# A change to a kernel

A Trainium2 kernel in raw Bass. Each change is traced through the code before it is run; then its result is given, and at the end why.

## The inputs

The reference program's inputs, by name, type and shape:

~~~text
x: float32 [32, 32, 256]
cond_2048: float32 [32, 256]
L0_cond_W_ih: float32 [256, 768]
L0_cond_W_hh: float32 [256, 768]
L0_cond_b_ih: float32 [768]
L0_cond_b_hh: float32 [768]
L0_ffn_w_router: float32 [256, 128]
L0_ffn_w_gate: float32 [256, 1024]
L0_ffn_w_up: float32 [256, 1024]
L0_ffn_w_down: float32 [128, 256]
L0_ffn_amplitudes: float32 [128, 8, 2]
L0_ffn_expert_scale: float32 [128]
L0_ffn_shared_w_gate: float32 [256, 256]
L0_ffn_shared_w_up: float32 [256, 256]
L0_ffn_shared_w_down: float32 [256, 256]
~~~

## The kernel

This version passes the check below. Parts that the changes do not touch are left out, as marked.

~~~python
from contextlib import ExitStack
import concourse.bass as bass
from concourse import mybir
F32 = mybir.dt.float32
F32R = mybir.dt.float32r
BF16 = mybir.dt.bfloat16
ALU = mybir.AluOpType
ACT = mybir.ActivationFunctionType
B, T, D = 32, 32, 256
P = 128
Q = 32
NJ = P // Q
FJ = D // NJ
KB = D // P
TC = P // B
NC = T // TC
E, K, I = 128, 8, 128
TOPK, EPS = 4, 1e-8
UW = 256
NU = K * I // UW + 1
NB = 3
LOWEST, HIGHEST = -3.0e38, 3.0e38
HN, R, Z, IN = 0, FJ, 2 * FJ, 3 * FJ
WARM = 10
SKEW = 2
EARLY = [4, 5, 6, 7, 10, 11, 14, 15, 18, 19, 22, 23, 26, 27, 30, 31]
EARLY_PAIRS = [[0], [1], [2], [3], [4, 5], [6, 7]]
TURN_PAIR = {0: 2, 2: 4, 3: 6}
KEEP_PAIR_SCALAR = {0: 2}
KEEP_PAIR_VECTOR = {2: 4, 3: 6}
HI_AT = [(0, 0), (0, 0), (0, 2), (2, 4), (4, 6), (6, 8), (8, 10)]
LO_VECTOR_AT = [[], [], [], [2], [4], [5], [8]]
LO_POOL_AT = [[], [], [0], [1], [3], [6], [7], [9]]
NE = len(EARLY)
def build(nc, x, cond, w_ih, w_hh, b_ih, b_hh, w_router, w_gate, w_up, w_down, amplitudes, expert_scale,
          sw_gate, sw_up, sw_down, out):
    with ExitStack() as ctx:
        def sb(name, shape, dt=F32):
            return ctx.enter_context(nc.sbuf_tensor(name, shape, dt))
        def bank(name):
            return ctx.enter_context(nc.psum_tensor(name, [P, 512], F32))
        def sem(name):
            return ctx.enter_context(nc.semaphore(name))
# ... lines 44 to 46 left out
        whi = sb("whi", [P, KB, 2, UW * NU], F32R)
        wlo = sb("wlo", [P, KB, 2, UW * NU], F32R)
        rraw = sb("rraw", [P, KB, E])
        wrouter = sb("wrouter", [P, KB, 2, E], F32R)
        draw = sb("draw", [P, 3, D])
        dhi_w = sb("dhi_w", [P, 3, D], F32R)
        dlo_w = sb("dlo_w", [P, 3, D], F32R)
# ... lines 54 to 73 left out
        hThi = sb("hThi", [P, 3, KB, B, TC], F32R)
        hTlo = sb("hTlo", [P, 3, KB, B, TC], F32R)
# ... lines 76 to 81 left out
        sc_out = sb("sc_out", [P, FJ, 2])
        th = sb("th", [P, 2, UW])
        p1 = sb("p1", [P, 2, UW])
        q = sb("q", [P, 2, K * I])
        shared = sb("shared", [P, 2, 2 * I])
        lx = sb("lx", [P, E + TOPK])
        v8 = sb("v8", [P, 8])
        keys = sb("keys", [P, 8])
        negmax = sb("negmax", [P, 1])
        ex = sb("ex", [P, E])
        exsum = sb("exsum", [P, 1])
        marked = sb("marked", [P, E + TOPK])
        em = sb("em", [P, E])
        sum4 = sb("sum4", [P, 1])
        den = sb("den", [P, 1])
        rec = sb("rec", [P, 1])
        emT = sb("emT", [P, P])
        coef = sb("coef", [P, 2, K])
        qc = sb("qc", [P, K * I])
        half = sb("half", [P, 4 * I])
        quarter = sb("quarter", [P, 2 * I])
        mixed = sb("mixed", [P, I])
        dhi = sb("dhi", [P, 2, 3, P], F32R)
        dlo = sb("dlo", [P, 2, 3, P], F32R)
        ot = sb("ot", [P, 2, D])
        gates = [bank("gates0"), bank("gates1")]
        unit_bank = [bank(f"unit{n}") for n in range(NB)]
        route = bank("route")
        turned = bank("turned")
        down = bank("down")
        LOGITS, EMT, COEF = slice(0, 2 * E), slice(2 * E, 3 * E), slice(3 * E, 3 * E + K)
        last_turned, last_down = gates[1], gates[0]
        early_bank = unit_bank + [turned, down]
        scaled_up = qc[:, 0:2 * UW].rearrange("p (n c) -> p n c", n=2)
        ld_bias = sem("ld_bias")
        ld_wih = [sem(f"ld_wih{s}") for s in range(KB)]
        ld_whh = sem("ld_whh")
        ld_h0 = sem("ld_h0")
        ld_x_first = sem("ld_x_first")
        ld_x = [sem(f"ld_x{pair}") for pair in range(NC // 2)]
        ld_mix = sem("ld_mix")
        ld_routed = [sem(f"ld_routed{pair}") for pair in range(2)]
        ld_shared = sem("ld_shared")
# ... lines 125 to 156 left out
        hTlo_ready = sem("hTlo_ready")
        logits_ready = sem("logits_ready")
        unit_ready = sem("unit_ready")
        th_ready = sem("th_ready")
        p1_ready = sem("p1_ready")
        q_ready = sem("q_ready")
        topk_step = sem("topk_step")
        ex_ready = sem("ex_ready")
        emT_turned = sem("emT_turned")
        emT_ready = sem("emT_ready")
        coef_psum = sem("coef_psum")
        coef_ready = sem("coef_ready")
        pool_mix = sem("pool_mix")
        turned_ready = sem("turned_ready")
        up_scaled = sem("up_scaled")
        dhi_ready = sem("dhi_ready")
        dlo_ready = sem("dlo_ready")
        dlo_last = sem("dlo_last")
        down_ready = sem("down_ready")
        out_ready = sem("out_ready")
        stored = [sem("stored0"), sem("stored1")]
        TOPK_STEPS = 7
        MIX_STEPS = 5
        PIECES = [(u, s) for u in range(NU) for s in range(KB)]
        LO_VECTOR = sum(LO_VECTOR_AT, [])
        LO_POOL = sum(LO_POOL_AT, [])
        LAST = NC - 1
        block = ctx.enter_context(nc.Block())
        def pairs(w):
            return w.rearrange("(p s) n -> p s n", s=KB)
        def natural(tile, columns):
            return tile[:, columns].rearrange("p (c s) -> p c s", s=KB)
        def by_block(tile, a):
            return tile[:, :, a].rearrange("p (s c) -> p c s", s=KB)
        def unit_order(p):
            return list(range(NU)) if p < NC - 1 else [NU - 1] + list(range(NU - 1))
        def load_x(queue, c0, c1):
            for c in range(c0, c1):
                queue.dma_start(xtok[:, c, :], x.rearrange("b (c t) d -> b c t d", t=TC)[:, c]).then_inc(ld_x[c // 2] if c else ld_x_first, 16)
        def x_block(t, s):
            return xT[:, t // TC, s, B * (t % TC):B * (t % TC + 1)]
        @block.sync
        def _(sp):
            load_x(sp, 0, 1)
            for s in range(KB):
                sp.dma_start(wih[:, s, :], pairs(w_ih)[:, s, :]).then_inc(ld_wih[s], 16)
            sp.dma_start(whh[:, :, 0:D], pairs(w_hh)[:, :, 2 * D:3 * D]).then_inc(ld_whh, 16)
            sp.dma_start(whh[:, :, D:3 * D], pairs(w_hh)[:, :, 0:2 * D]).then_inc(ld_whh, 16)
            sp.wait_ge(ld_wih[0], 16)
            load_x(sp, 2, NC)
            sp.dma_start(rraw[:, :, :], pairs(w_router)).then_inc(ld_router, 16)
            for pair in range(2):
                cols = slice(2 * UW * pair, 2 * UW * (pair + 1))
                for a, w in enumerate((w_gate, w_up)):
                    sp.dma_start(wraw[:, :, a, cols], pairs(w)[:, :, cols])\
                        .then_inc(ld_routed[pair], 16)
            for a, w in enumerate((sw_gate, sw_up)):
                sp.dma_start(wraw[:, :, a, K * I:K * I + 2 * I], pairs(w))\
                    .then_inc(ld_shared, 16)
            sp.dma_start(amp[:, :, :], amplitudes).then_inc(ld_mix, 16)
            sp.dma_start(scale_e[:, :], expert_scale.rearrange("(e o) -> e o", o=1)).then_inc(ld_mix, 16)
            sp.dma_start(draw[:, 0, :], w_down).then_inc(ld_down, 16)
            sp.dma_start(draw[:, 1:3, :], sw_down.rearrange("(s p) n -> p s n", p=P)).then_inc(ld_down, 16)
            def store(p):
                sp.wait_ge(out_ready, p + 1)
                sp.dma_start(out.rearrange("b (c t) d -> c b t d", t=TC)[p], ot[:, p % 2, :])\
                    .then_inc(stored[p % 2], 16)
            for p in range(NC):
                store(p)
            for parity in range(2):
                sp.wait_ge(stored[parity], 16 * (NC // 2))
        @block.gpsimd
        def _(pool):
# ... lines 230 to 238 left out
            def halves(t):
                c, k = t // TC, t % TC
                pool.wait_ge(hT_ready, t + 2)
                if k == 0 and c >= 3:
                    pool.wait_ge(unit_ready, NU * (c - 2))
                pool.tensor_copy(hThi[:, c % 3, :, :, k], hT[:, c % 2, :, k, :]).then_inc(hThi_ready, 1)
                pool.wait_ge(hThi_ready, t + 1)
                pool.tensor_tensor(hTlo[:, c % 3, :, :, k], hT[:, c % 2, :, k, :],
                                   hThi[:, c % 3, :, :, k].bitcast(F32), ALU.subtract).then_inc(hTlo_ready, 1)
            def scale_basis(p, part):
                if part == 0:
                    pool.wait_ge(coef_ready, p + 1)
                pool.wait_ge(q_ready, NU * p + 2 * (part + 1))
                ks, cols = slice(K // 2 * part, K // 2 * (part + 1)), slice(K // 2 * I * part, K // 2 * I * (part + 1))
                pool.tensor_tensor(qc[:, cols].rearrange("p (k i) -> p k i", i=I),
                                   q[:, p % 2, cols].rearrange("p (k i) -> p k i", i=I),
                                   coef[:, p % 2, ks].rearrange("p (k o) -> p k o", o=1).to_broadcast([P, K // 2, I]),
                                   ALU.mult).then_inc(pool_mix, 1)
            def add_basis(p):
                pool.wait_ge(pool_mix, MIX_STEPS * p + 2)
                pool.tensor_tensor(half[:, :], qc[:, 0:4 * I], qc[:, 4 * I:8 * I], ALU.add).then_inc(pool_mix, 1)
                pool.wait_ge(pool_mix, MIX_STEPS * p + 3)
                pool.tensor_tensor(quarter[:, :], half[:, 0:2 * I], half[:, 2 * I:4 * I], ALU.add)\
                    .then_inc(pool_mix, 1)
                pool.wait_ge(pool_mix, MIX_STEPS * p + 4)
                if p >= 1:
                    pool.wait_ge(turned_ready, p)
                pool.tensor_tensor(mixed[:, :], quarter[:, 0:I], quarter[:, I:2 * I], ALU.add)\
                    .then_inc(pool_mix, 1)
            def lo_piece(i):
                u, s = PIECES[i]
                cols = slice(UW * u, UW * (u + 1))
                pool.wait_ge(w_hi, i + 2)
                for a in range(2):
                    last = pool.tensor_tensor(wlo[:, s, a, cols], wraw[:, s, a, cols], whi[:, s, a, cols].bitcast(F32),
                                              ALU.subtract)
                last.then_inc(w_lo_pool, 1)
            def lo_down():
                pool.wait_ge(w_hi, len(PIECES) + 2)
                for a in range(3):
                    last = pool.tensor_tensor(dlo_w[:, a, :], draw[:, a, :], dhi_w[:, a, :].bitcast(F32), ALU.subtract)
                last.then_inc(w_lo_pool, 1)
            def mixing(f):
                p, k = f // TC, f % TC
                if p >= 0 and k == 3:
                    scale_basis(p, 0)
                if p >= 1 and k == 0:
                    scale_basis(p - 1, 1)
                    add_basis(p - 1)
# ... lines 288 to 301 left out
            scaled = q[:, LAST % 2, :]
            pool.wait_ge(q_ready, NU * LAST + 3)
            pool.tensor_tensor(half[:, 0:2 * I], scaled[:, 0:2 * I], scaled[:, 2 * I:4 * I], ALU.add)\
                .then_inc(tail_mix, 1)
            pool.wait_ge(tail_mix, 1)
            pool.wait_ge(q_ready, NU * LAST + 4)
            pool.tensor_tensor(quarter[:, :], half[:, 0:2 * I], scaled[:, 4 * I:6 * I], ALU.add).then_inc(tail_mix, 1)
        @block.scalar
        def _(act):
            for name, dst in ((b_ih, bi4), (b_hh, bh4)):
                act.dma_start(dst[:, :, :], name.rearrange("(g j c) -> j g c", g=3, j=NJ)).then_inc(ld_bias, 16)
            for j in range(NJ):
                act.dma_start(h0[Q * j:Q * (j + 1), :], cond[:, FJ * j:FJ * (j + 1)]).then_inc(ld_h0, 16)
            load_x(act, 1, 2)
            def keep_bias():
                act.wait_ge(bias_raised, 1)
                act.activation(bias[:, :], down[:, 0:4 * FJ], ACT.Copy).then_inc(bias_ready, 1)
            def load_gates(t):
                if t == 2:
                    act.wait_ge(bias_ready, 1)
                if t == EARLY[0]:
                    act.wait_ge(early_hn, 1)
                if t in EARLY:
                    act.wait_ge(early_ready, EARLY.index(t) // 2 + 1)
                act.activation(gates[t % 2][:, 0:4 * FJ], early[:, EARLY.index(t), :] if t in EARLY else bias[:, :],
                               ACT.Copy).then_inc(gates_loaded, 1)
            def keep_x_pair(c):
                act.wait_ge(x_raised, c + 2)
                act.activation(xT[:, c:c + 2, :, :].rearrange("p c s (t b) -> p (c s) t b", t=TC),
                               route[:, 0:4 * P].rearrange("p (a b t) -> p a t b", a=2 * KB, t=TC), ACT.Copy)\
                    .then_inc(x_pair_turned, 1)
            def tanh_rz(t):
                act.wait_ge(gates_ready, t + 1)
                act.activation(trz[:, :], gates[t % 2][:, R:R + 2 * FJ], ACT.Tanh, scale=0.5).then_inc(rz_ready, 1)
                act.wait_ge(rz_ready, t + 1)
                act.activation(by_block(sc_mul, 1), natural(trz, slice(FJ, 2 * FJ)), ACT.Copy, bias=0.5, scale=-0.5)\
                    .then_inc(omz_ready, 1)
            def tanh_n(t):
                act.wait_ge(pre_ready, t + 1)
                act.activation(by_block(sc_add, 0), natural(pre, slice(0, FJ)), ACT.Tanh).then_inc(n_ready, 1)
            def hi_router():
                act.wait_ge(ld_router, 16)
                act.activation(wrouter[:, :, 0, :], rraw[:, :, :], ACT.Copy).then_inc(w_hi, 1)
            def hi_pieces(first, end):
                for u, s in PIECES[first:end]:
                    cols = slice(UW * u, UW * (u + 1))
                    act.wait_ge(ld_routed[u // 2] if u < NU - 1 else ld_shared, 16 * 2)
                    act.activation(whi[:, s, :, cols], wraw[:, s, :, cols], ACT.Copy).then_inc(w_hi, 1)
            def hi_down():
                act.wait_ge(ld_down, 32)
                act.activation(dhi_w[:, :, :], draw[:, :, :], ACT.Copy).then_inc(w_hi, 1)
            def tanh_gate(n):
                act.wait_ge(unit_ready, n + 1)
                if n >= 2:
                    act.wait_ge(p1_ready, n - 1)
                act.activation(th[:, n % 2, :], unit_bank[n % NB][:, 0:UW], ACT.Tanh, scale=0.5)\
                    .then_inc(th_ready, 1)
            def softmax_exp(p):
                act.wait_ge(topk_step, TOPK_STEPS * p + 3)
                act.activation(ex[:, :], lx[:, 0:E], ACT.Exp, bias=negmax[:, :], accum_out=exsum[:, :])\
                    .then_inc(ex_ready, 1)
            def copy_emT(p):
                act.wait_ge(emT_turned, p + 1)
                act.activation(emT[:, :], route[:, EMT], ACT.Copy).then_inc(emT_ready, 1)
            def scale_up(u):
                n = NU * LAST + 1 + u
                act.wait_ge(unit_ready, n + 1)
                if u == 0:
                    act.wait_ge(coef_ready, NC)
                    act.wait_ge(pool_mix, MIX_STEPS * (LAST - 1) + 3)
                if u >= 2:
                    act.wait_ge(q_ready, n - 1)
                for k in range(2):
                    last = act.activation(scaled_up[:, u % 2, I * k:I * (k + 1)],
                                          unit_bank[n % NB][:, UW + I * k:UW + I * (k + 1)], ACT.Copy,
                                          scale=coef[:, LAST % 2, 2 * u + k:2 * u + k + 1])
                last.then_inc(up_scaled, 1)
            def hi_turned(p, source, parts, step):
                act.wait_ge(turned_ready, step)
                if p >= 2:
                    act.wait_ge(down_ready, p - 1)
                act.activation(dhi[:, p % 2, parts, :], source[:, 0:3 * P].rearrange("p (a b) -> p a b", a=3)[:, parts],
                               ACT.Copy).then_inc(dhi_ready, 1)
            def prepare(t):
                if t + 2 < T:
                    load_gates(t + 2)
                if t == 1:
                    hi_router()
                if t in KEEP_PAIR_SCALAR:
                    keep_x_pair(KEEP_PAIR_SCALAR[t])
                if t < len(HI_AT):
                    hi_pieces(*HI_AT[t])
            def slot(f):
                p, k = f // TC, f % TC
                if p < 0:
                    return
                if k == 0:
                    if p >= 1:
                        tanh_gate(NU * p - 1)
                elif k == 1:
                    softmax_exp(p)
                    tanh_gate(NU * p)
                elif k == 2:
                    tanh_gate(NU * p + 1)
                    copy_emT(p)
                    if p >= 1:
                        hi_turned(p - 1, turned, slice(0, 3), p)
                elif k == 3:
                    tanh_gate(NU * p + 2)
                    tanh_gate(NU * p + 3)
                    if p == 0:
                        hi_down()
            keep_bias()
            for c in range(NC):
                for k in range(TC):
                    t = TC * c + k
                    tanh_rz(t)
                    tanh_n(t)
                    prepare(t)
                    slot(t - TC - SKEW)
            for f in range(T - TC - SKEW, TC * LAST):
                slot(f)
            tanh_gate(NU * LAST - 1)
            softmax_exp(LAST)
            tanh_gate(NU * LAST)
            copy_emT(LAST)
            for u in range(NU - 1):
                scale_up(u)
                tanh_gate(NU * LAST + 1 + u)
                if u == 0:
                    hi_turned(LAST, last_turned, slice(1, 3), LAST)
                if u == 1:
                    hi_turned(LAST - 1, turned, slice(0, 3), LAST + 1)
            hi_turned(LAST, last_turned, slice(0, 1), LAST + 2)
        @block.tensor
        def _(pe):
            def spread_bias(dst, fresh):
                for j in range(NJ):
                    last = pe.matmul(dst[Q * j:Q * (j + 1), 0:4 * FJ], pick4[:, j, :], bsum[:, :],
                                     start=fresh, stop=True, skip_group_check=True)
                return last
            def turn_x(c, dst, half):
                pe.wait_ge(ld_x_first if c == 0 else ld_x[c // 2], 16 if c < 2 else 32)
                for s in range(KB):
                    last = pe.transpose(dst[:, 2 * P * half + P * s:2 * P * half + P * (s + 1)],
                                        xtok[:, c, :].rearrange("p (f s) -> p s f", s=KB)[:, s, :], ident[:, :])
                last.then_inc(x_raised, 1)
            def wait_x(t):
                c = t // TC
                if c < 2:
                    pe.wait_ge(x_turned, c + 1)
                elif c < 4:
                    pe.wait_ge(x_pair_turned, 1)
                else:
                    pe.wait_ge(x_turned, c // 2 + 1)
# ... lines 457 to 469 left out
            def early_x_pair(n):
# ... lines 471 to 475 left out
                for a, t in enumerate(EARLY[2 * n:2 * n + 2]):
                    wait_x(t)
                    for s in range(KB):
                        for j in range(NJ):
                            last = pe.matmul(dst[Q * j:Q * (j + 1), 4 * FJ * a + R:4 * FJ * (a + 1)], x_block(t, s),
                                             wih[:, s, :].rearrange("p (g j c) -> p j g c", g=3, j=NJ)[:, j],
                                             start=(s == 0), stop=(s == KB - 1), skip_group_check=True)
                last.then_inc(early_raised, 1)
            def turn_x_pair(c):
                wait_x(TC * (c - 1))
                turn_x(c, route, 0)
                turn_x(c + 1, route, 1)
            def h_part(t):
# ... lines 489 to 494 left out
                for s in range(KB):
                    for j in range(NJ):
                        st = hT0[:, B * s:B * (s + 1)] if t == 0 else hT[:, (t - 1) // TC % 2, s, (t - 1) % TC, :]
                        last = pe.matmul(g[Q * j:Q * (j + 1), HN:HN + 3 * FJ], st,
                                         whh[:, s, :].rearrange("p (g j c) -> p j g c", g=3, j=NJ)[:, j],
                                         start=False, stop=(s == KB - 1), skip_group_check=True)
                last.then_inc(gates_ready, 1)
            def wait_low(u, s):
                i = PIECES.index((u, s))
                if i in LO_VECTOR:
                    pe.wait_ge(w_lo, LO_VECTOR.index(i) + 2)
                else:
                    pe.wait_ge(w_lo_pool, LO_POOL.index(i) + 1)
            def three(dst, p, u, blocks):
                cols = slice(UW * u, UW * (u + 1))
                for s in blocks:
                    if p == 0:
                        pe.wait_ge(w_hi, PIECES.index((u, s)) + 2)
                    for n, (st, w) in enumerate(((hThi, whi), (hTlo, whi), (hThi, wlo))):
                        if p == 0 and n == 2:
                            wait_low(u, s)
                        last = pe.matmul(dst, st[:, p % 3, s, :, :].rearrange("p b t -> p (b t)"), w[:, s, :, cols],
                                         start=(s == 0 and n == 0), stop=(s == KB - 1 and n == 2))
                return last
            def logits(p):
# ... lines 520 to 524 left out
                for s in range(KB):
                    pe.matmul(route[:, LOGITS], hThi[:, p % 3, s, :, :].rearrange("p b t -> p (b t)"),
                              wrouter[:, s, :, :].rearrange("p a e -> p (a e)"),
                              start=(s == 0), stop=False, skip_group_check=True)
                pe.wait_ge(hTlo_ready, TC * (p + 1))
                for s in range(KB):
                    last = pe.matmul(route[:, 0:E], hTlo[:, p % 3, s, :, :].rearrange("p b t -> p (b t)"),
                                     wrouter[:, s, 0, :], start=False, stop=(s == KB - 1), skip_group_check=True)
                last.then_inc(logits_ready, 1)
            def unit(n, blocks):
                p = n // NU
                u = unit_order(p)[n % NU]
                if 0 in blocks:
                    if n >= NB:
                        pe.wait_ge(q_ready, n - NB + 1)
                    else:
                        pe.wait_ge(early_ready, 1 + max(i for i in range(NE // 2) if i % len(early_bank) == n))
                last = three(unit_bank[n % NB][:, :].rearrange("p (g n) -> p g n", g=2), p, u, blocks)
                if KB - 1 in blocks:
                    last.then_inc(unit_ready, 1)
            def turn_em(p):
                pe.wait_ge(topk_step, TOPK_STEPS * p + 5)
                pe.transpose(route[:, EMT], em[:, :], ident[:, :]).then_inc(emT_turned, 1)
            def coefficients(p):
                if p == 0:
                    pe.wait_ge(mix_step, 6)
                pe.wait_ge(emT_ready, p + 1)
                pe.matmul(route[:, COEF], emT[:, :], mix[:, :], start=True, stop=True).then_inc(coef_psum, 1)
            def turn_hidden(p):
                pe.wait_ge(q_ready, NU * (p + 1))
                pe.wait_ge(pool_mix, MIX_STEPS * (p + 1))
                if p >= 1:
                    pe.wait_ge(dlo_ready, p)
                else:
                    pe.wait_ge(early_ready, NE // 2)
                pe.transpose(turned[:, 0:P], mixed[:, :], ident[:, :])
                pe.transpose(turned[:, P:2 * P], shared[:, p % 2, 0:P], ident[:, :])
                pe.transpose(turned[:, 2 * P:3 * P], shared[:, p % 2, P:2 * P], ident[:, :]).then_inc(turned_ready, 1)
            def project(p):
                if p == 0:
                    pe.wait_ge(w_lo_pool, len(LO_POOL) + 1)
                pe.wait_ge(dlo_ready, p + 1)
                if p >= 1:
                    pe.wait_ge(out_ready, p)
                for a in range(3):
                    for n, (st, w) in enumerate(((dhi, dhi_w), (dhi, dlo_w), (dlo, dhi_w))):
                        last = pe.matmul(down[:, 0:D], st[:, p % 2, a, :], w[:, a, :],
                                         start=(a == 0 and n == 0), stop=(a == 2 and n == 2))
                last.then_inc(down_ready, 1)
            def last_shared_turned():
                pe.wait_ge(q_ready, NU * LAST + 1)
                for a in range(1, 3):
                    last = pe.transpose(last_turned[:, P * a:P * (a + 1)], shared[:, LAST % 2, P * (a - 1):P * a],
                                        ident[:, :])
                last.then_inc(turned_ready, 1)
            def last_shared_projected():
                pe.wait_ge(dlo_last, 1)
                for a in range(1, 3):
                    for n, (st, w) in enumerate(((dhi, dhi_w), (dhi, dlo_w), (dlo, dhi_w))):
                        pe.matmul(last_down[:, 0:D], st[:, LAST % 2, a, :], w[:, a, :],
                                  start=(a == 1 and n == 0), stop=False, skip_group_check=True)
            def last_mixed_turned():
                pe.wait_ge(tail_mix, 2)
                for n, part in enumerate((quarter[:, 0:I], quarter[:, I:2 * I], q[:, LAST % 2, 6 * I:7 * I],
                                          q[:, LAST % 2, 7 * I:8 * I])):
                    if n == 2:
                        pe.wait_ge(q_ready, NU * NC)
                    last = pe.matmul(last_turned[:, 0:P], part, ident[:, :], start=(n == 0), stop=(n == 3))
                last.then_inc(turned_ready, 1)
            def last_mixed_projected():
                pe.wait_ge(dhi_ready, LAST + 2)
                for n, (st, w) in enumerate(((dhi, dhi_w), (dhi, dlo_w), (dlo, dhi_w))):
                    if n == 2:
                        pe.wait_ge(dlo_last, 2)
                    last = pe.matmul(last_down[:, 0:D], st[:, LAST % 2, 0, :], w[:, 0, :],
                                     start=False, stop=(n == 2), skip_group_check=True)
                last.then_inc(down_ready, 1)
            def prepare(t):
                if t < len(EARLY_PAIRS):
                    for n in EARLY_PAIRS[t]:
                        early_x_pair(n)
                if t in TURN_PAIR:
                    turn_x_pair(TURN_PAIR[t])
            def filler(f):
                p, k = f // TC, f % TC
                if p >= 0:
                    if k == 0 and p == 0:
                        pe.wait_ge(x_turned, 4)
                    if k == 0:
                        logits(p)
                        unit(NU * p, range(KB))
                        unit(NU * p + 1, [0])
                    if k == 1:
                        unit(NU * p + 1, [1])
                        unit(NU * p + 2, range(KB))
                    if k == 2:
                        turn_em(p)
# ... lines 622 to 625 left out
                    if k == 3:
                        if p >= 1:
                            project(p - 1)
                        unit(NU * p + 4, range(KB))
            def keep_warm(count, dst=turned):
                for _ in range(count):
                    pe.matmul(dst[:, 0:2 * P], empty[:, 0:P], empty[:, :], start=True, stop=True, skip_group_check=True)
# ... lines 633 to 637 left out
            pe.wait_ge(bias_step, 3)
            spread_bias(down, True).then_inc(bias_raised, 1)
            spread_bias(gates[0], False)
            spread_bias(gates[1], False)
# ... lines 642 to 648 left out
            keep_warm(3)
            for c in range(NC):
                for k in range(TC):
                    t = TC * c + k
                    h_part(t)
                    if 1 <= t < T - 1 and t + 1 not in EARLY:
                        x_part(t + 1)
                    prepare(t)
                    filler(t - TC - SKEW)
            for f in range(T - TC - SKEW, TC * LAST):
                filler(f)
            n = NU * LAST
            logits(LAST)
            unit(n, range(KB))
            unit(n + 1, range(KB))
            turn_em(LAST)
            unit(n + 2, [0])
            coefficients(LAST)
            last_shared_turned()
            unit(n + 2, [1])
            turn_hidden(LAST - 1)
            unit(n + 3, range(KB))
            unit(n + 4, range(KB))
            last_shared_projected()
            project(LAST - 1)
            last_mixed_turned()
            last_mixed_projected()
        @block.vector
        def _(dve):
            dve.memset(empty[:, :], 0.0).then_inc(empty_ready, 1)
            dve.memset(pick4[:, :, :], 0.0).then_inc(zeroed, 1)
            dve.memset(ident[:, :], 0.0).then_inc(zeroed, 1)
            dve.memset(sc_mul[:, :, :], 0.0).then_inc(zeroed, 1)
            dve.memset(lx[:, E:E + TOPK], LOWEST).then_inc(zeroed, 1)
            dve.memset(keys[:, TOPK:8], LOWEST).then_inc(zeroed, 1)
            dve.wait_ge(ld_bias, 32)
            dve.tensor_copy(bsum[:, HN:HN + FJ], bh4[:, 2, :]).then_inc(bias_step, 1)
            dve.tensor_tensor(bsum[:, R:R + 2 * FJ].rearrange("j (g c) -> j g c", g=2),
                              bi4[:, 0:2, :], bh4[:, 0:2, :], ALU.add).then_inc(bias_step, 1)
            dve.tensor_copy(bsum[:, IN:IN + FJ], bi4[:, 2, :]).then_inc(bias_step, 1)
            dve.wait_ge(bias_step, 3)
            dve.wait_ge(zeroed, 5)
            def keep_x(c):
                dve.wait_ge(x_raised, c + 1)
                dve.tensor_copy(xT[:, c, :, :].rearrange("p s (t b) -> p s t b", t=TC),
                                (route, unit_bank[2])[c][:, 0:2 * P].rearrange("p (s b t) -> p s t b", s=KB, t=TC))\
                    .then_inc(x_turned, 1)
            def keep_x_pair(c):
                dve.wait_ge(x_raised, c + 2)
                dve.tensor_copy(xT[:, c:c + 2, :, :].rearrange("p c s (t b) -> p (c s) t b", t=TC),
                                route[:, 0:4 * P].rearrange("p (a b t) -> p a t b", a=2 * KB, t=TC))\
                    .then_inc(x_turned, 1)
            def keep_early(n):
                dve.wait_ge(early_raised, n + 1)
                if n == 0:
                    dve.wait_ge(bias_ready, 1)
                dve.tensor_tensor(early[:, 2 * n:2 * n + 2, R:4 * FJ],
                                  early_bank[n % len(early_bank)][:, :].rearrange("p (a c) -> p a c", a=2)[:, :, R:4 * FJ],
                                  bias[:, R:4 * FJ].rearrange("p (o c) -> p o c", o=1).to_broadcast([P, 2, 3 * FJ]),
                                  ALU.add).then_inc(early_ready, 1)
            keep_x(0)
            dve.wait_ge(ld_h0, 16 * NJ)
            dve.transpose(hT0[:, :].rearrange("p (s b) -> p s b", s=KB), h0[:, :].rearrange("p (c s) -> p s c", s=KB)).then_inc(hT_ready, 1)
            dve.tensor_scalar(hhalf[:, :], h0[:, :], 0.5, None, ALU.mult).then_inc(hhalf_ready, 1)
            keep_x(1)
            def gru_step(t):
# ... lines 715 to 717 left out
                dve.scalar_tensor_tensor(out=m[:, :], in0=trz[:, 0:FJ], scalar=1.0, in1=g[:, HN:HN + FJ],
                                         op0=ALU.add, op1=ALU.mult).then_inc(m_ready, 1)
                dve.wait_ge(m_ready, t + 1)
                dve.scalar_tensor_tensor(out=pre[:, :], in0=m[:, :], scalar=0.5, in1=g[:, IN:IN + FJ],
                                         op0=ALU.mult, op1=ALU.add).then_inc(pre_ready, 1)
                dve.wait_ge(hhalf_ready, t + 1)
                dve.scalar_tensor_tensor(out=by_block(sc_add, 1), in0=natural(trz, slice(FJ, 2 * FJ)), scalar=1.0,
                                         in1=natural(hhalf, slice(0, FJ)),
                                         op0=ALU.add, op1=ALU.mult).then_inc(blend_ready, 1)
                dve.wait_ge(blend_ready, t + 1)
                dve.wait_ge(n_ready, t + 1)
                dve.tensor_tensor_scan(sc_out[:, :, :].rearrange("p f a -> p (f a)"),
                                       sc_mul[:, :, :].rearrange("p f a -> p (f a)"),
                                       sc_add[:, :, :].rearrange("p f a -> p (f a)"),
                                       0.0, ALU.mult, ALU.add).then_inc(h_ready, 1)
                dve.wait_ge(h_ready, t + 1)
                if k == 0 and c >= 2:
                    dve.wait_ge(hTlo_ready, TC * (c - 1))
                dve.transpose(hT[:, c % 2, :, k, :], sc_out[:, :, 1]).then_inc(hT_ready, 1)
                dve.tensor_scalar(natural(hhalf, slice(0, FJ)), by_block(sc_out, 1), 0.5, None, ALU.mult).then_inc(hhalf_ready, 1)
            def lo_router():
                dve.wait_ge(w_hi, 1)
                dve.tensor_tensor(wrouter[:, :, 1, :], rraw[:, :, :],
                                  wrouter[:, :, 0, :].bitcast(F32), ALU.subtract).then_inc(w_lo, 1)
            def lo_piece(i):
                u, s = PIECES[i]
                cols = slice(UW * u, UW * (u + 1))
                dve.wait_ge(w_hi, i + 2)
                dve.tensor_tensor(wlo[:, s, :, cols], wraw[:, s, :, cols], whi[:, s, :, cols].bitcast(F32),
                                  ALU.subtract).then_inc(w_lo, 1)
            def mixing_table(step):
# ... lines 749 to 752 left out
                if step == 0:
                    dve.tensor_tensor(amp2[:, :, :], amp[:, :, :], amp[:, :, :], ALU.mult).then_inc(mix_step, 1)
                elif step == 1:
                    dve.tensor_tensor(pk[:, :], amp2[:, :, 0], amp2[:, :, 1], ALU.add).then_inc(mix_step, 1)
                elif step == 2:
                    dve.tensor_reduce(psum_k[:, :], pk[:, :], mybir.AxisListType.X, ALU.add).then_inc(mix_step, 1)
                elif step == 3:
                    dve.tensor_scalar(prec[:, :], psum_k[:, :], EPS, None, ALU.add).then_inc(mix_step, 1)
                elif step == 4:
                    dve.reciprocal(prec[:, :], prec[:, :]).then_inc(mix_step, 1)
# ... lines 763 to 765 left out
            def gated_p1(n):
                dve.wait_ge(th_ready, n + 1)
                if n >= 2:
                    dve.wait_ge(q_ready, n - 1)
                dve.scalar_tensor_tensor(out=p1[:, n % 2, :], in0=th[:, n % 2, :], scalar=1.0,
                                         in1=unit_bank[n % NB][:, 0:UW], op0=ALU.add, op1=ALU.mult)\
                    .then_inc(p1_ready, 1)
            def gated_q(n):
                p = n // NU
                u = unit_order(p)[n % NU]
                dve.wait_ge(p1_ready, n + 1)
                if n % NU == 0 and p >= 2:
                    dve.wait_ge(pool_mix, MIX_STEPS * (p - 2) + 2)
                dst = q[:, p % 2, UW * u:UW * (u + 1)] if u < NU - 1 else shared[:, p % 2, :]
                dve.scalar_tensor_tensor(out=dst, in0=p1[:, n % 2, :], scalar=0.5, in1=unit_bank[n % NB][:, UW:2 * UW],
                                         op0=ALU.mult, op1=ALU.mult).then_inc(q_ready, 1)
            def scaled_q(u):
                n = NU * LAST + 1 + u
                dve.wait_ge(p1_ready, n + 1)
                dve.wait_ge(up_scaled, u + 1)
                dve.tensor_tensor(q[:, LAST % 2, UW * u:UW * (u + 1)], p1[:, n % 2, :], scaled_up[:, u % 2, :],
                                  ALU.mult).then_inc(q_ready, 1)
            def copy_logits(p):
                dve.wait_ge(logits_ready, p + 1)
                dve.tensor_reduce(lx[:, 0:E], route[:, LOGITS].rearrange("p (a e) -> p e a", a=2), mybir.AxisListType.X,
                                  ALU.add).then_inc(lx_ready, 1)
            def topk_max(p):
                dve.wait_ge(lx_ready, p + 1)
                dve.max(v8[:, :], lx[:, 0:E]).then_inc(topk_step, 1)
            def topk_keys(p):
                dve.wait_ge(topk_step, TOPK_STEPS * p + 1)
                dve.tensor_scalar(negmax[:, :], v8[:, 0:1], -1.0, None, ALU.mult).then_inc(topk_step, 1)
                dve.tensor_copy(keys[:, 0:TOPK], v8[:, 0:TOPK]).then_inc(topk_step, 1)
            def topk_mark(p):
                dve.wait_ge(topk_step, TOPK_STEPS * p + 3)
                dve.match_replace(out=marked[:, :], in_to_replace=keys[:, :], in_values=lx[:, :],
                                  imm_value=HIGHEST).then_inc(topk_step, 1)
            def topk_em(p):
                dve.wait_ge(topk_step, TOPK_STEPS * p + 4)
                dve.wait_ge(ex_ready, p + 1)
                dve.scalar_tensor_tensor(out=em[:, :], in0=marked[:, 0:E], scalar=HIGHEST, in1=ex[:, :],
                                         op0=ALU.is_equal, op1=ALU.mult, accum_out=sum4[:, :]).then_inc(topk_step, 1)
            def topk_den(p):
                dve.wait_ge(topk_step, TOPK_STEPS * p + 5)
                dve.scalar_tensor_tensor(out=den[:, :], in0=exsum[:, :], scalar=EPS, in1=sum4[:, :],
                                         op0=ALU.mult, op1=ALU.add).then_inc(topk_step, 1)
            def topk_rec(p):
                dve.wait_ge(topk_step, TOPK_STEPS * p + 6)
                dve.reciprocal(rec[:, :], den[:, :]).then_inc(topk_step, 1)
            def scale_coefficients(p):
                dve.wait_ge(topk_step, TOPK_STEPS * (p + 1))
                dve.wait_ge(coef_psum, p + 1)
                dve.tensor_scalar(coef[:, p % 2, :], route[:, COEF], rec[:, :], 0.5 if p == LAST else 1.0,
                                  ALU.mult, ALU.mult).then_inc(coef_ready, 1)
            def lo_turned(p, source, parts, step):
                dve.wait_ge(dhi_ready, step)
                dve.tensor_tensor(dlo[:, p % 2, parts, :],
                                  source[:, 0:3 * P].rearrange("p (a b) -> p a b", a=3)[:, parts],
                                  dhi[:, p % 2, parts, :].bitcast(F32), ALU.subtract)\
                    .then_inc(dlo_ready if p < LAST else dlo_last, 1)
            def residual(p, source):
                dve.wait_ge(down_ready, p + 1)
                if p >= 2:
                    dve.wait_ge(ld_x[p // 2], 32)
                else:
                    dve.wait_ge(ld_x_first if p == 0 else ld_x[0], 16)
                if p >= 2:
                    dve.wait_ge(stored[p % 2], 16 * (p // 2))
                dve.tensor_tensor(ot[:, p % 2, :], source[:, 0:D], xtok[:, p, :], ALU.add).then_inc(out_ready, 1)
            def prepare(t):
                if t < len(EARLY_PAIRS):
                    for n in EARLY_PAIRS[t]:
                        keep_early(n)
                if t in KEEP_PAIR_VECTOR:
                    keep_x_pair(KEEP_PAIR_VECTOR[t])
                if t == 2:
                    lo_router()
                if t < len(LO_VECTOR_AT):
                    for i in LO_VECTOR_AT[t]:
                        lo_piece(i)
            def slot(f):
# ... lines 847 to 881 left out
                elif k == 3:
# ... lines 883 to 886 left out
                    if 1 <= p < LAST - 1:
                        residual(p - 1, down)
            for c in range(NC):
                for k in range(TC):
                    gru_step(TC * c + k)
                    prepare(TC * c + k)
                    slot(TC * c + k - TC - SKEW)
            for f in range(T - TC - SKEW, TC * LAST):
                slot(f)
            n = NU * LAST
            copy_logits(LAST)
            topk_max(LAST)
            topk_keys(LAST)
            gated_p1(n - 1)
            topk_mark(LAST)
            gated_q(n - 1)
            topk_em(LAST)
            topk_den(LAST)
            gated_p1(n)
            topk_rec(LAST)
            gated_q(n)
            residual(LAST - 2, down)
            scale_coefficients(LAST)
            for u in range(NU - 1):
                gated_p1(n + 1 + u)
                scaled_q(u)
                if u == 0:
                    lo_turned(LAST, last_turned, slice(1, 3), LAST)
                if u == 1:
                    lo_turned(LAST - 1, turned, slice(0, 3), LAST + 1)
            residual(LAST - 1, down)
            lo_turned(LAST, last_turned, slice(0, 1), LAST + 2)
            residual(LAST, last_down)
_INS = ['x', 'cond_2048', 'L0_cond_W_ih', 'L0_cond_W_hh', 'L0_cond_b_ih', 'L0_cond_b_hh', 'L0_ffn_w_router',
        'L0_ffn_w_gate', 'L0_ffn_w_up', 'L0_ffn_w_down', 'L0_ffn_amplitudes', 'L0_ffn_expert_scale',
        'L0_ffn_shared_w_gate', 'L0_ffn_shared_w_up', 'L0_ffn_shared_w_down']
_OUT = ((B, T, D), 'float32')
def kernel(**inputs):
    import numpy as _np
    import concourse.bacc as _bacc
    from concourse import mybir as _mybir
    from concourse.bass_utils import run_bass_kernel_spmd as _run
    nc = _bacc.Bacc("TRN2", target_bir_lowering=False, num_devices=1)
    arrays, args = {}, []
    for name in _INS:
        a = _np.ascontiguousarray(inputs[name])
        arrays[f"in_{name}_dram"] = a
        args.append(nc.dram_tensor(f"in_{name}_dram", a.shape, _mybir.dt.from_np(a.dtype), kind="ExternalInput").ap())
    shape, dtype = _OUT
    out = nc.dram_tensor("out_0_dram", shape, _mybir.dt.from_np(_np.dtype(dtype)), kind="ExternalOutput").ap()
# ... lines 937 to 940 left out
~~~

## The check

Each version is built for the chip and then run in the instruction-level simulator with its race detector on. The run must end, and the outputs must be finite and agree with the reference within bounds. A version can fail by a data race, a semaphore race, a deadlock, NaN or inf, wrong values, a read of memory that it has not written, or a refusal by the build. The simulator fills memory that was never written with NaN and refuses most reads of bytes that still belong to an earlier tile. The race detector takes semaphore waits and drains, with what follows from them, as order. Queue order serves between TensorE's matmuls and transposes, except in the row-tile case below; on another engine it does not order a compute instruction's write after an earlier compute instruction's read, whatever the distance. It also counts as data races, when nothing orders them, two engines on one PSUM bank and 32-partition quadrant, reads included; two matmuls from different row tiles of one tiling mode into one bank and quadrant; and two Pool instructions in which different Q7 cores both read or both write the same 16 partitions, the cores being counted from each operand's start partition. A wait on an engine's compute instruction covers its earlier compute instructions. Most reads of SBUF or PSUM bytes last written under another tensor's name are refused, padding included.

## Change 1, to the kernel above

~~~diff
--- before.py
+++ after.py
@@ -103,6 +103,7 @@
         mixed = sb("mixed", [P, I])
         dhi = sb("dhi", [P, 2, 3, P], F32R)
         dlo = sb("dlo", [P, 2, 3, P], F32R)
+        last_mixed = sb("last_mixed", [P, P])
         ot = sb("ot", [P, 2, D])
         gates = [bank("gates0"), bank("gates1")]
         unit_bank = [bank(f"unit{n}") for n in range(NB)]
@@ -172,6 +173,7 @@
         dhi_ready = sem("dhi_ready")
         dlo_ready = sem("dlo_ready")
         dlo_last = sem("dlo_last")
+        last_mixed_ready = sem("last_mixed_ready")
         down_ready = sem("down_ready")
         out_ready = sem("out_ready")
         stored = [sem("stored0"), sem("stored1")]
@@ -376,6 +378,15 @@
                                           unit_bank[n % NB][:, UW + I * k:UW + I * (k + 1)], ACT.Copy,
                                           scale=coef[:, LAST % 2, 2 * u + k:2 * u + k + 1])
                 last.then_inc(up_scaled, 1)
+            def last_half(k):
+                n = NU * NC - 1
+                bank = unit_bank[(n + k) % NB]
+                cols = slice(I * k, I * (k + 1))
+                act.wait_ge(unit_ready, n + k + 1)
+                act.wait_ge(q_ready, n - 1)
+                act.activation(scaled_up[:, 1, cols], bank[:, I:2 * I], ACT.Copy,
+                               scale=coef[:, LAST % 2, K - 2 + k:K - 1 + k]).then_inc(up_scaled, 1)
+                act.activation(th[:, n % 2, cols], bank[:, 0:I], ACT.Tanh, scale=0.5).then_inc(th_ready, 1)
             def hi_turned(p, source, parts, step):
                 act.wait_ge(turned_ready, step)
                 if p >= 2:
@@ -425,14 +436,15 @@
             softmax_exp(LAST)
             tanh_gate(NU * LAST)
             copy_emT(LAST)
-            for u in range(NU - 1):
+            for u in range(NU - 2):
                 scale_up(u)
                 tanh_gate(NU * LAST + 1 + u)
                 if u == 0:
                     hi_turned(LAST, last_turned, slice(1, 3), LAST)
                 if u == 1:
                     hi_turned(LAST - 1, turned, slice(0, 3), LAST + 1)
-            hi_turned(LAST, last_turned, slice(0, 1), LAST + 2)
+            last_half(0)
+            last_half(1)
         @block.tensor
         def _(pe):
             def spread_bias(dst, fresh):
@@ -542,6 +554,16 @@
                 last = three(unit_bank[n % NB][:, :].rearrange("p (g n) -> p g n", g=2), p, u, blocks)
                 if KB - 1 in blocks:
                     last.then_inc(unit_ready, 1)
+            def last_half(k):
+                n = NU * NC - 1
+                cols = slice(I * (K - 2 + k), I * (K - 1 + k))
+                pe.wait_ge(q_ready, n + k - NB + 1)
+                dst = unit_bank[(n + k) % NB][:, 0:2 * I].rearrange("p (g n) -> p g n", g=2)
+                for s in range(KB):
+                    for i, (st, w) in enumerate(((hThi, whi), (hTlo, whi), (hThi, wlo))):
+                        last = pe.matmul(dst, st[:, LAST % 3, s, :, :].rearrange("p b t -> p (b t)"), w[:, s, :, cols],
+                                         start=(s == 0 and i == 0), stop=(s == KB - 1 and i == 2))
+                last.then_inc(unit_ready, 1)
             def turn_em(p):
                 pe.wait_ge(topk_step, TOPK_STEPS * p + 5)
                 pe.transpose(route[:, EMT], em[:, :], ident[:, :]).then_inc(emT_turned, 1)
@@ -587,17 +609,14 @@
                 pe.wait_ge(tail_mix, 2)
                 for n, part in enumerate((quarter[:, 0:I], quarter[:, I:2 * I], q[:, LAST % 2, 6 * I:7 * I],
                                           q[:, LAST % 2, 7 * I:8 * I])):
-                    if n == 2:
-                        pe.wait_ge(q_ready, NU * NC)
+                    if n >= 2:
+                        pe.wait_ge(q_ready, NU * NC + n - 2)
                     last = pe.matmul(last_turned[:, 0:P], part, ident[:, :], start=(n == 0), stop=(n == 3))
                 last.then_inc(turned_ready, 1)
             def last_mixed_projected():
-                pe.wait_ge(dhi_ready, LAST + 2)
-                for n, (st, w) in enumerate(((dhi, dhi_w), (dhi, dlo_w), (dlo, dhi_w))):
-                    if n == 2:
-                        pe.wait_ge(dlo_last, 2)
-                    last = pe.matmul(last_down[:, 0:D], st[:, LAST % 2, 0, :], w[:, 0, :],
-                                     start=False, stop=(n == 2), skip_group_check=True)
+                pe.wait_ge(last_mixed_ready, 1)
+                last = pe.matmul(last_down[:, 0:D], last_mixed[:, :], draw[:, 0, :],
+                                 start=False, stop=True, skip_group_check=True)
                 last.then_inc(down_ready, 1)
             def prepare(t):
                 if t < len(EARLY_PAIRS):
@@ -668,7 +687,8 @@
             unit(n + 2, [1])
             turn_hidden(LAST - 1)
             unit(n + 3, range(KB))
-            unit(n + 4, range(KB))
+            last_half(0)
+            last_half(1)
             last_shared_projected()
             project(LAST - 1)
             last_mixed_turned()
@@ -785,6 +805,21 @@
                 dve.wait_ge(up_scaled, u + 1)
                 dve.tensor_tensor(q[:, LAST % 2, UW * u:UW * (u + 1)], p1[:, n % 2, :], scaled_up[:, u % 2, :],
                                   ALU.mult).then_inc(q_ready, 1)
+            def last_half(k):
+                n = NU * NC - 1
+                cols = slice(I * k, I * (k + 1))
+                dve.wait_ge(th_ready, n + k + 1)
+                dve.wait_ge(q_ready, n - 1)
+                dve.scalar_tensor_tensor(out=p1[:, n % 2, cols], in0=th[:, n % 2, cols], scalar=1.0,
+                                         in1=unit_bank[(n + k) % NB][:, 0:I], op0=ALU.add, op1=ALU.mult)\
+                    .then_inc(p1_ready, 1)
+                dve.wait_ge(p1_ready, n + k + 1)
+                dve.wait_ge(up_scaled, NU - 1 + k)
+                dve.tensor_tensor(q[:, LAST % 2, I * (K - 2 + k):I * (K - 1 + k)], p1[:, n % 2, cols],
+                                  scaled_up[:, 1, cols], ALU.mult).then_inc(q_ready, 1)
+            def keep_last_mixed():
+                dve.wait_ge(turned_ready, LAST + 2)
+                dve.tensor_copy(last_mixed[:, :], last_turned[:, 0:P]).then_inc(last_mixed_ready, 1)
             def copy_logits(p):
                 dve.wait_ge(logits_ready, p + 1)
                 dve.tensor_reduce(lx[:, 0:E], route[:, LOGITS].rearrange("p (a e) -> p e a", a=2), mybir.AxisListType.X,
@@ -907,15 +942,17 @@
             gated_q(n)
             residual(LAST - 2, down)
             scale_coefficients(LAST)
-            for u in range(NU - 1):
+            for u in range(NU - 2):
                 gated_p1(n + 1 + u)
                 scaled_q(u)
                 if u == 0:
                     lo_turned(LAST, last_turned, slice(1, 3), LAST)
                 if u == 1:
                     lo_turned(LAST - 1, turned, slice(0, 3), LAST + 1)
+            last_half(0)
+            last_half(1)
             residual(LAST - 1, down)
-            lo_turned(LAST, last_turned, slice(0, 1), LAST + 2)
+            keep_last_mixed()
             residual(LAST, last_down)
 _INS = ['x', 'cond_2048', 'L0_cond_W_ih', 'L0_cond_W_hh', 'L0_cond_b_ih', 'L0_cond_b_hh', 'L0_ffn_w_router',
         'L0_ffn_w_gate', 'L0_ffn_w_up', 'L0_ffn_w_down', 'L0_ffn_amplitudes', 'L0_ffn_expert_scale',
~~~

### Trace

1. The hunks, in the diff's order.
- Allocations: `last_mixed`, [128,128] F32, 512 bytes per partition.
- Semaphore `last_mixed_ready`.
- ACT `last_half(k)`: reads a unit bank and `coef`; writes `scaled_up[:, 1]` and `th[:, 1]`; increments `up_scaled`, `th_ready`.
- ACT tail: the loop goes to `NU - 2`, two halves are added, and the final `hi_turned` goes.
- PE `last_half(k)`: writes 256 columns of a unit bank; `unit_ready`.
- PE `last_mixed_turned`: separate `q_ready` waits. `last_mixed_projected`: one F32 matmul from `last_mixed` and `draw`.
- PE tail: `unit(n + 4, ...)` becomes two halves.
- DVE `last_half`, `keep_last_mixed`; the tail loop is shortened and the final `lo_turned` replaced.

2. Constants: UW=256, NU = 1024/256+1 = 5, TC=4, NC=8, LAST=7, NB=3. In the last chunk `unit_order` is [4,0,1,2,3], so units 35 to 39 are shared, u0, u1, u2, u3. In every `last_half`, n = 39. Half 0 uses bank 39%3=0 and half 1 uses bank 40%3=1. The old unit 39 is thus split into counts 39 and 40.

3. PE half: are the columns right? `slice(I * (K - 2 + k), I * (K - 1 + k))` gives 768:896 and 896:1024, which is u3 halved. `dst` is bank columns 0:256 seen as (2,128), and `w[:, s, :, cols]` is [128,2,128]. Gate lands in 0:128 and up in 128:256. ACT reads up from `bank[:, I:2*I]` and gate from `bank[:, 0:I]`. The first of six matmuls starts, the last stops, so every column read is overwritten rather than added to stale values.

4. May PE overwrite the banks? `pe.wait_ge(q_ready, n + k - NB + 1)` is 37 and 38. Bank 0 held unit 36, and its last reader precedes `scaled_q(0)`, which makes q_ready 37 (35 units give 35, unit 35 gives 36). Bank 1 held unit 37, closed at 38. `scaled_q` waits `up_scaled` and p1, so ACT's scale and tanh reads are included: DVE's p1 waited on `th_ready`, whose instruction follows `scale_up` on ACT. No reader remains unordered.

5. ACT half: `unit_ready` reaches 39 after unit 38, then 40 and 41; the waits are `n + k + 1` = 40, 41. Slot reuse: `scaled_up[:, 1]` was last used at u=1, read by `scaled_q(1)`, q_ready 38; u=2 used slot 0. `act.wait_ge(q_ready, n - 1)` is 38. `th[:, 1]` was read by `gated_p1(37)`, which precedes q_ready 38. Both slots are free. `scaled_up` aliases `qc`; Pool's last read of `qc` was covered at `scale_up(0)` by pool_mix 33, and the printed Pool tail touches only `q`, `half` and `quarter`. The scale columns are 6 and 7, matching 2u+k at u=3, and coef_ready 8 was awaited at u=0.

6. DVE half, counts. up_scaled: 3 after u=0..2, then 4 and 5; waits `NU - 1 + k` = 4, 5. th_ready: 39 after tanh 38, then 40, 41; waits 40, 41. p1_ready: 39, then 40, 41; waits 40, 41. q_ready: 39, then 40, 41. Each semaphore has one incrementing engine, so no wait can be met by the wrong increment. `p1[:, 1]` was last read by `scaled_q(1)`, and `q_ready` 38 covers that read. Half 1 writes columns 128:256 while half 0 used 0:128.

7. Do ACT and DVE meet in one bank? DVE reads bank 0 only after th_ready 40, and that tanh is ACT's last access to bank 0. Half 1 on ACT is in bank 1, where DVE waits for 41. PE fills bank 1 while others read bank 0. The Trainium skill's PSUM page makes collisions a matter of bank and quadrant; these are different banks.

8. Are q's readers right? Pool waits q_ready 38 and 39 for u0..u1 and u2, unchanged. PE's four parts end with 6I:7I and 7I:8I under `NU * NC + n - 2` = 40, 41, exactly the two half outputs. Old q slot 1 contents (chunk 5) were released at pool_mix 27 before `gated_q(35)`.

9. Could the tail lock? PE runs unit 38 (q 36), halves (q 37, 38), `last_shared_projected` (dlo_last 1), `project(6)` (dlo_ready 7, out_ready 6), `last_mixed_turned`, `last_mixed_projected`. q_ready 38 needs unit 37 only. turned_ready reaches 7 at `last_shared_turned` and 8 at `turn_hidden(6)`, both issued before the halves, so ACT's and DVE's u=0 and u=1 steps proceed. DVE then does the halves, `residual(6)` (down_ready 7 from `project(6)`), and `keep_last_mixed` at turned_ready 9. PE reaches 9 after q_ready 41 and tail_mix 2, neither behind residual(6). The chain runs forward and no cycle appears.

10. What went with the removals? PE lost waits on dhi_ready 9 and dlo_last 2; `dhi[:, 1, 0]` and `dlo[:, 1, 0]` now have neither writer nor reader for the last chunk. dhi_ready ends at 8, and the remaining waits are 7 and 8. dlo_last ends at 1, the only value awaited. The shared projection reads only a=1,2.

11. `last_mixed_turned` clears bits in gates[1] and writes columns 0:128. Are the shared columns still being read there? DVE's `lo_turned(LAST, 1:3)` signals dlo_last 1 after waiting on ACT's dhi_ready; PE awaited it in `last_shared_projected`. Closed.

12. New projection. `last_mixed` is written whole, 128 by 128, by DVE from F32 PSUM, and PE waits `last_mixed_ready` 1. The following PE writes go to gates[0], so the copy meets no PE write in gates[1]. Is `draw` loaded as far as PE knows? `project(0)` waits `w_lo_pool`, `len(LO_POOL) + 1`, the last being `lo_down`, which waits w_hi, set by `hi_down` after ld_down 32. That orders the DMA before PE. Both operands are plain F32, as in `emT` with `mix`. The orientation matches `dhi` with `dhi_w`.

13. Accumulation in gates[0]: the shared part starts once at a=1, n=0 over columns 0:256 and sets the bits; `project(6)` uses `down`, another bank. The final `start=False` matmul therefore adds. One F32 product replaces a three-term split, so accuracy should not fall. down_ready becomes 8, awaited by `residual(7)`.

14. Resources: 512 bytes and one semaphore are small, and PSUM stays at eight banks. Left-out parts of `h_part`, `logits`, `gru_step` and `slot` are unchanged by the diff.

15. Weighing: no fault was found. The riskiest new access is PE's second half writing unit bank 1 early; `pe.wait_ge(q_ready, n + k - NB + 1)` at 38 closes it. The remaining doubt is the mixed F32R and F32 accumulation group, about which the Trainium skill does not say anything against. The forecast is a pass.

Verdict before the run: it passes the check (chance of passing: 90 in 100).

### Result

The version passed the check. It also gave the right result on a Trainium2 chip.

## Why change 1 passed

A near version failed with a data race:

~~~text
PsumBankConflict: PSUM bank conflict (core 0): Activation READ(unit0) and the earlier DVE READ(unit0) both use PSUM bank 2, partitions 0-31, and nothing orders them: the earlier instruction is DVE instruction #383 and engine Activation is only synchronized with DVE instructions through #382.
[cut]
~~~

From that version to this one:

~~~diff
--- before.py
+++ after.py
@@ -384,9 +384,8 @@
                 cols = slice(I * k, I * (k + 1))
                 act.wait_ge(unit_ready, n + k + 1)
-                act.wait_ge(p1_ready, n - 1)
-                act.activation(th[:, n % 2, cols], bank[:, 0:I], ACT.Tanh, scale=0.5).then_inc(th_ready, 1)
                 act.wait_ge(q_ready, n - 1)
                 act.activation(scaled_up[:, 1, cols], bank[:, I:2 * I], ACT.Copy,
                                scale=coef[:, LAST % 2, K - 2 + k:K - 1 + k]).then_inc(up_scaled, 1)
+                act.activation(th[:, n % 2, cols], bank[:, 0:I], ACT.Tanh, scale=0.5).then_inc(th_ready, 1)
             def hi_turned(p, source, parts, step):
                 act.wait_ge(turned_ready, step)
@@ -439,6 +438,6 @@
             copy_emT(LAST)
             for u in range(NU - 2):
+                scale_up(u)
                 tanh_gate(NU * LAST + 1 + u)
-                scale_up(u)
                 if u == 0:
                     hi_turned(LAST, last_turned, slice(1, 3), LAST)
~~~

The place most open to breakage is a unit bank that ACT reads twice, gate and up, while DVE reads its gate columns. The PSUM page decides it: ScalarE and VectorE reads of one bank and quadrant at once collide, even on disjoint columns.

In `last_half`, the up copy (`scaled_up[:, 1, cols]`) comes first and the tanh, with `.then_inc(th_ready, 1)`, last. DVE's `dve.wait_ge(th_ready, n + k + 1)` waits for 40 and 41, which also covers ACT's earlier copy. The tail loop has the same order: `scale_up(u)` before `tanh_gate(NU * LAST + 1 + u)`.

The near version raised `th_ready` before the up read, in both places. DVE could start its gate read while ACT was still to read the same bank. The message, "Activation READ(unit0) and the earlier DVE READ(unit0)", is that pair in kind. It does not name the trip: unit 36 and the first half (count 39) both use `unit0`. Likely it is unit 36. At u = 0 ACT awaits `coef_ready` 8, raised by `scale_coefficients(LAST)`, which `gated_p1` follows directly in DVE's printed code; this fits "only synchronized with DVE instructions through #382" against #383.

The trace in hindsight. The forecast was right. Step 7 decided it: DVE reads `unit0` after `th_ready` 40, and that tanh is ACT's last access to the bank. It covered only the halves; for unit 36, the likelier pair in the near run, step 4 states the loop's order (the `th_ready` instruction follows `scale_up` on ACT), but uses it only to clear PE's overwrite of the bank, not to ask whether ACT and DVE read the bank at once. Step 15 ranked PE's refill of bank 1 as the riskiest access, though the near run broke on the ACT and DVE reads.



Step 12 relied on `lo_down` being called in left-out Pool lines; `project(0)` needs its increment to pass. The result settles the doubt about adding an F32 matmul to the F32R group in `last_down`, in the simulator and on the chip run.

To carry over. When ACT reads one PSUM bank and quadrant more than once before DVE reads it, check that what DVE waits on covers ACT's last read there, even where the reads touch different columns.
